# A change to a kernel

A Trainium2 kernel in raw Bass. Each change is traced through the code before it is run; then its result is given, and at the end why.

## The inputs

From the reference program:

~~~python
kernel_name = 'mk_recurrent_d2_jaxref_r8_5a5467'
~~~

The reference program's inputs, by name, type and shape:

~~~text
L0_attn_x: float32 [4, 256, 256]
L0_attn_wq: float32 [256, 256]
L0_attn_bq: float32 [256]
L0_attn_wk: float32 [256, 64]
L0_attn_bk: float32 [64]
L0_attn_wv: float32 [256, 64]
L0_attn_bv: float32 [64]
L0_attn_wo: float32 [256, 256]
L0_attn_bo: float32 [256]
L0_ffn_W_up: float32 [1024, 256]
L0_ffn_b_up: float32 [1024]
L0_ffn_W_down: float32 [128, 1024]
L0_ffn_b_down: float32 [128]
L0_ffn_W_q: float32 [1024, 128]
L0_ffn_keys: float32 [8, 45, 2, 64]
L0_ffn_down_embed: float32 [2048, 128]
L0_ffn_up_embed: float32 [2048, 256]
L1_attn_Wq: float32 [256, 256]
L1_attn_Wkv: float32 [256, 128]
L1_attn_Wo: float32 [256, 256]
L1_attn_bo: float32 [256]
L1_ffn_weight: int8 [256, 256]
L1_ffn_w_scale: float32 [256, 1]
L1_ffn_bias: float32 [256]
~~~

## The kernel

This version passes the check below. Parts that the changes do not touch are left out, as marked.

~~~python
import concourse.bass as bass
from concourse import mybir
from concourse.alu_op_type import AluOpType as ALU
from contextlib import ExitStack
F32 = mybir.dt.float32
BF16 = mybir.dt.bfloat16
F16 = mybir.dt.float16
I32 = mybir.dt.int32
U32 = mybir.dt.uint32
I8 = mybir.dt.int8
ACT = mybir.ActivationFunctionType
AX = mybir.AxisListType
P = 128
B, S, D = 4, 256, 256
# ... lines 15 to 26 left out
CLEARED_FROM = 64
# ... lines 28 to 55 left out
PE_PLAN = """
# ... lines 57 to 68 left out
    max0:1.28 max0:1.29 max0:1.30 max0:1.31 keep:2.0 norm1:0.0 add:0.23 qkv1:0.0 turnq:0.0 nm0:1.0 add:0.24 sim:2.0 sc0:1.0
    sc0:1.1 sc0:1.2 quant:0.0 sim:2.1 sc0:1.3 add:0.25 pv0:1.0 pv0:1.1 sc0:1.4 sc0:1.5 sc0:1.6 max1:0.0 sc0:1.7 max1:0.1 pv0:1.2
    sc0:1.8 pv0:1.3 sc0:1.9 sc0:1.10 max1:0.2 sc0:1.11 max1:0.3 pv0:1.4 sc0:1.12 pv0:1.5 sc0:1.13 sc0:1.14 max1:0.4 sc0:1.15
    pv0:1.6 sc0:1.16 add:0.26 pv0:1.7 sc0:1.17 sc0:1.18 sc0:1.19 max1:0.5 add:0.27 pv0:1.8 pv0:1.9 sc0:1.20 sc0:1.21 sc0:1.22
    max1:0.6 max1:0.7 sc0:1.23 max1:0.8 pv0:1.10 sc0:1.24 pv0:1.11 sc0:1.25 sc0:1.26 sc0:1.27 max1:0.9 max1:0.10 pv0:1.12
    pv0:1.13 add:0.28 sc0:1.28 sc0:1.29 sc0:1.30 max1:0.11 sc0:1.31 pv0:1.14 pv0:1.15 qkv0:2.0 add:0.29 nm1:0.0 ctx0:1.0 sc1:0.0
# ... lines 75 to 79 left out
    max0:2.31 keep:3.0 norm1:1.0 sim:3.0 add:0.40 nm0:2.0 qkv1:1.0 sc0:2.0 sc0:2.1 sc0:2.2 add:0.41 ctx1:0.0 sc0:2.3 pv0:2.0
# ... lines 81 to 83 left out
    sc0:2.28 max1:1.0 sc0:2.29 max1:1.1 pv0:2.13 sc0:2.30 pv0:2.14 sc0:2.31 max1:1.2 max1:1.3 add:0.45 pv0:2.15 max1:1.4
    qkv0:3.0 max1:1.5 ctx0:2.0 add:0.46 flip0:2.0 add:0.47 proj0:2.0 max1:1.6 max1:1.7 max0:3.0 max0:3.1 add:0.48 add:0.49
    max0:3.2 max0:3.3 max0:3.4 max0:3.5 max0:3.6 max0:3.7 add:0.50 max0:3.8 max0:3.9 max0:3.10 max0:3.11 max0:3.12 max0:3.13
    max0:3.14 add:0.51 max0:3.15 max1:1.8 max1:1.9 max0:3.16 max1:1.10 max1:1.11 max0:3.17 add:0.52 max0:3.18 max0:3.19
# ... lines 88 to 90 left out
    sc0:3.3 pv0:3.0 sc0:3.4 sc0:3.5 norm1:2.0 pv0:3.1 sc0:3.6 sc0:3.7 pv0:3.2 sc0:3.8 qkv1:2.0 add:0.56 pv0:3.3 sc0:3.9 sc0:3.10
    sc0:3.11 flip1:1.0 pv0:3.4 sc0:3.12 pv0:3.5 sc0:3.13 sc0:3.14 proj1:1.0 add:0.57 pv0:3.6 sc0:3.15 sc0:3.16 sc0:3.17 pv0:3.7
    sc0:3.18 add:0.58 sc0:3.19 pv0:3.8 sc0:3.20 sc0:3.21 max1:2.0 pv0:3.9 sc0:3.22 sc0:3.23 max1:2.1 pv0:3.10 sc0:3.24 sc0:3.25
    max1:2.2 pv0:3.11 add:0.59 pv0:3.12 sc0:3.26 sc0:3.27 sc0:3.28 max1:2.3 max1:2.4 sc0:3.29 max1:2.5 pv0:3.13 sc0:3.30
    pv0:3.14 sc0:3.31 max1:2.6 add:0.60 pv0:3.15 max1:2.7 max1:2.8 max1:2.9 max1:2.10 max1:2.11 turnq:2.0 add:0.61 ctx0:3.0
    nm1:2.0 quant:2.0 flip0:3.0 sc1:2.0 add:0.62 proj0:3.0 sc1:2.1 sc1:2.2 sc1:2.3 pv1:2.0 sc1:2.4 add:0.63 pv1:2.1 sc1:2.5
    sc1:2.6 sc1:2.7 pv1:2.2 sc1:2.8 pv1:2.3 sc1:2.9 sc1:2.10 sc1:2.11 pv1:2.4 norm1:3.0 pv1:2.5 qkv1:3.0 ctx1:2.0 flip1:2.0
    proj1:2.0 warm:3.0 max1:3.0 max1:3.1 max1:3.2 max1:3.3 max1:3.4 max1:3.5 max1:3.6 max1:3.7 max1:3.8 max1:3.9 max1:3.10 max1:3.11
# ... lines 99 to 101 left out
ACT_PLAN = """
    init:0.0 norm0:0.0 init:0.1 up:0.0 up:0.1 up:0.2 init:0.2 up:0.3 fold:0.0 down:0.0 sim:0.0 qkv0:0.0 texp:0.2 keep:0.0
    sim:0.1 texp:0.3 tanh:0.0 diag:0.0 tanh:0.1 texp:0.1 diag:0.1 tanh:0.2 diag:0.2 tanh:0.3 diag:0.3 tanh:0.4 diag:0.4
    norm0:1.0 tanh:0.5 diag:0.5 up:1.0 up:1.1 up:1.2 tanh:0.6 up:1.3 diag:0.6 tanh:0.7 diag:0.7 down:1.0 gate:0.0 tanh:0.8
    diag:0.8 tanh:0.9 diag:0.9 keep:1.0 tanh:0.10 nm0:0.0 sim:1.0 diag:0.10 sim:1.1 sc0:0.0 sc0:0.1 sc0:0.2 sc0:0.3 tanh:0.11
    sc0:0.4 sc0:0.5 sc0:0.6 diag:0.11 texp:1.0 sc0:0.7 sc0:0.8 sc0:0.9 sc0:0.10 sc0:0.11 tanh:0.12 sc0:0.12 sc0:0.13 sc0:0.14
    diag:0.12 sc0:0.15 tanh:0.13 sc0:0.16 sc0:0.17 diag:0.13 ev0:0.0 sc0:0.18 sc0:0.19 sc0:0.20 sc0:0.21 sc0:0.22 sc0:0.23
    texp:1.1 sc0:0.24 tanh:0.14 sc0:0.25 sc0:0.26 sc0:0.27 sc0:0.28 sc0:0.29 diag:0.14 sc0:0.30 sc0:0.31 tanh:0.15 diag:0.15
    ev0:0.1 qkv0:1.0 norm0:2.0 tanh:0.16 up:2.0 diag:0.16 up:2.1 flip0:0.0 tanh:0.17 up:2.2 diag:0.17 up:2.3 proj0:0.0 tanh:0.18
    gate:0.1 down:2.0 diag:0.18 tanh:0.19 diag:0.19 tanh:0.20 diag:0.20 tanh:0.21 diag:0.21 tanh:0.22 diag:0.22 tanh:0.23
    diag:0.23 keep:2.0 norm1:0.0 tanh:0.24 qkv1:0.0 diag:0.24 gate:1.0 turnq:0.0 nm0:1.0 tanh:0.25 sim:2.0 sc0:1.0 diag:0.25
    sc0:1.1 sc0:1.2 quant:0.0 sc0:1.3 sim:2.1 sc0:1.4 sc0:1.5 sc0:1.6 out1:0.0 sc0:1.7 sc0:1.8 tanh:0.26 sc0:1.9 sc0:1.10
    sc0:1.11 sc0:1.12 sc0:1.13 diag:0.26 sc0:1.14 sc0:1.15 tanh:0.27 texp:2.0 sc0:1.16 diag:0.27 ev0:1.0 sc0:1.17 sc0:1.18
    sc0:1.19 sc0:1.20 sc0:1.21 sc0:1.22 sc0:1.23 sc0:1.24 tanh:0.28 sc0:1.25 sc0:1.26 sc0:1.27 diag:0.28 sc0:1.28 tanh:0.29
    sc0:1.29 sc0:1.30 sc0:1.31 diag:0.29 ev0:1.1 qkv0:2.0 nm1:0.0 tanh:0.30 texp:2.1 sc1:0.0 sc1:0.1 sc1:0.2 diag:0.30 sc1:0.3
    tanh:0.31 flip0:1.0 sc1:0.4 diag:0.31 proj0:1.0 ev1:0.0 sc1:0.5 sc1:0.6 sc1:0.7 sc1:0.8 tanh:0.32 gate:1.1 diag:0.32 sc1:0.9
    sc1:0.10 sc1:0.11 tanh:0.33 ev1:0.1 diag:0.33 norm0:3.0 tanh:0.34 diag:0.34 up:3.0 up:3.1 tanh:0.35 up:3.2 diag:0.35 up:3.3
    tanh:0.36 diag:0.36 down:3.0 tanh:0.37 diag:0.37 tanh:0.38 diag:0.38 tanh:0.39 diag:0.39 gate:2.0 tanh:0.40 keep:3.0
    diag:0.40 norm1:1.0 sim:3.0 nm0:2.0 tanh:0.41 diag:0.41 qkv1:1.0 sc0:2.0 sc0:2.1 sc0:2.2 sc0:2.3 sc0:2.4 sc0:2.5 sc0:2.6
    sc0:2.7 texp:3.0 sc0:2.8 tanh:0.42 sc0:2.9 sc0:2.10 sc0:2.11 sc0:2.12 sc0:2.13 diag:0.42 sc0:2.14 sc0:2.15 tanh:0.43
    sc0:2.16 diag:0.43 sc0:2.17 sc0:2.18 sc0:2.19 ev0:2.0 sim:3.1 sc0:2.20 sc0:2.21 sc0:2.22 flip1:0.0 tanh:0.44 sc0:2.23
    sc0:2.24 sc0:2.25 diag:0.44 sc0:2.26 sc0:2.27 sc0:2.28 tanh:0.45 sc0:2.29 sc0:2.30 diag:0.45 sc0:2.31 ev0:2.1 tanh:0.46
    qkv0:3.0 texp:3.1 diag:0.46 tanh:0.47 diag:0.47 flip0:2.0 tanh:0.48 proj0:2.0 diag:0.48 tanh:0.49 gate:2.1 diag:0.49
    tanh:0.50 diag:0.50 tanh:0.51 diag:0.51 tanh:0.52 diag:0.52 nm1:1.0 tanh:0.53 diag:0.53 sc1:1.0 sc1:1.1 tanh:0.54 sc1:1.2
    sc1:1.3 diag:0.54 ev1:1.0 sc1:1.4 sc1:1.5 turnq:1.0 sc1:1.6 sc1:1.7 tanh:0.55 quant:1.0 sc1:1.8 diag:0.55 nm0:3.0 sc1:1.9
    sc1:1.10 sc1:1.11 out1:1.0 ev1:1.1 sc0:3.0 sc0:3.1 sc0:3.2 sc0:3.3 sc0:3.4 tanh:0.56 sc0:3.5 gate:3.0 norm1:2.0 sc0:3.6
    diag:0.56 sc0:3.7 sc0:3.8 qkv1:2.0 tanh:0.57 sc0:3.9 sc0:3.10 sc0:3.11 flip1:1.0 sc0:3.12 diag:0.57 sc0:3.13 sc0:3.14
    tanh:0.58 sc0:3.15 diag:0.58 sc0:3.16 sc0:3.17 ev0:3.0 sc0:3.18 sc0:3.19 sc0:3.20 sc0:3.21 tanh:0.59 sc0:3.22 sc0:3.23
    diag:0.59 sc0:3.24 sc0:3.25 sc0:3.26 sc0:3.27 sc0:3.28 tanh:0.60 sc0:3.29 diag:0.60 sc0:3.30 sc0:3.31 ev0:3.1 tanh:0.61
    diag:0.61 turnq:2.0 nm1:2.0 tanh:0.62 diag:0.62 quant:2.0 flip0:3.0 sc1:2.0 out1:2.0 tanh:0.63 proj0:3.0 sc1:2.1 diag:0.63
    sc1:2.2 sc1:2.3 sc1:2.4 ev1:2.0 gate:3.1 sc1:2.5 sc1:2.6 sc1:2.7 sc1:2.8 sc1:2.9 sc1:2.10 sc1:2.11 norm1:3.0 ev1:2.1
    qkv1:3.0 flip1:2.0 turnq:3.0 quant:3.0 nm1:3.0 out1:3.0 sc1:3.0 sc1:3.1 sc1:3.2 sc1:3.3 sc1:3.4 sc1:3.5 ev1:3.0 sc1:3.6
    sc1:3.7 sc1:3.8 sc1:3.9 sc1:3.10 sc1:3.11 ev1:3.1 flip1:3.0
"""
DVE_PLAN = """
    norm0:0.0 hs:0.0 hs:0.1 hs:0.2 hs:0.3 topv:0.2 topi:0.2 topp:0.2 topl:0.2 topv:0.3 topw:0.2 topi:0.3 topp:0.3 topl:0.3
    dots:0.0 split0:0.0 zs:0.0 topw:0.3 topv:0.1 acc:0.0 topi:0.1 dots:0.1 topp:0.1 zs:0.1 topl:0.1 acc:0.1 dots:0.2 max0:0.0
    max0:0.1 max0:0.2 zs:0.2 dots:0.3 acc:0.2 zs:0.3 max0:0.3 acc:0.3 max0:0.4 max0:0.5 max0:0.6 topw:0.1 dots:0.4 norm0:1.0
    zs:0.4 max0:0.7 acc:0.4 max0:0.8 dots:0.5 max0:0.9 zs:0.5 acc:0.5 hs:1.0 dots:0.6 hs:1.1 max0:0.10 hs:1.2 zs:0.6 max0:0.11
    hs:1.3 acc:0.6 max0:0.12 max0:0.13 dots:0.7 max0:0.14 zs:0.7 acc:0.7 max0:0.15 max0:0.16 mix:0.0 max0:0.17 max0:0.18
    dots:0.8 max0:0.19 max0:0.20 max0:0.21 zs:0.8 max0:0.22 acc:0.8 max0:0.23 max0:0.24 max0:0.25 dots:0.9 max0:0.26 max0:0.27
    max0:0.28 zs:0.9 max0:0.29 acc:0.9 max0:0.30 max0:0.31 nm0:0.0 dots:0.10 zs:0.10 acc:0.10 topv:1.0 topi:1.0 dots:0.11
    topp:1.0 zs:0.11 topl:1.0 acc:0.11 dots:0.12 topw:1.0 topv:1.1 zs:0.12 dots:0.13 acc:0.12 zs:0.13 topi:1.1 acc:0.13 topp:1.1
    dots:0.14 topl:1.1 zs:0.14 dots:0.15 acc:0.14 zs:0.15 topw:1.1 acc:0.15 norm0:2.0 dots:0.16 split0:1.0 over0:0.0 over0:0.1
    zs:0.16 acc:0.16 dots:0.17 hs:2.0 hs:2.1 zs:0.17 acc:0.17 hs:2.2 hs:2.3 res0:0.0 dots:0.18 mix:0.1 zs:0.18 acc:0.18 max0:1.0
    res0:0.1 max0:1.1 max0:1.2 dots:0.19 max0:1.3 max0:1.4 max0:1.5 zs:0.19 norm1:0.0 acc:0.19 dots:0.20 max0:1.6 max0:1.7
    max0:1.8 zs:0.20 max0:1.9 acc:0.20 max0:1.10 max0:1.11 max0:1.12 dots:0.21 max0:1.13 max0:1.14 max0:1.15 zs:0.21 max0:1.16
    acc:0.21 max0:1.17 max0:1.18 max0:1.19 dots:0.22 max0:1.20 max0:1.21 max0:1.22 zs:0.22 max0:1.23 acc:0.22 max0:1.24
    max0:1.25 max0:1.26 dots:0.23 max0:1.27 max0:1.28 max0:1.29 zs:0.23 max0:1.30 acc:0.23 max0:1.31 round1:0.0 dots:0.24
    mix:1.0 nm0:1.0 zs:0.24 acc:0.24 split1:0.0 dots:0.25 zs:0.25 acc:0.25 topv:2.0 out1:0.0 topi:2.0 dots:0.26 max1:0.0
    max1:0.1 topp:2.0 zs:0.26 dots:0.27 acc:0.26 zs:0.27 max1:0.2 acc:0.27 max1:0.3 max1:0.4 max1:0.5 topl:2.0 dots:0.28
    max1:0.6 max1:0.7 max1:0.8 zs:0.28 topw:2.0 acc:0.28 dots:0.29 max1:0.9 max1:0.10 topv:2.1 zs:0.29 max1:0.11 acc:0.29
    nm1:0.0 topi:2.1 dots:0.30 topp:2.1 split0:2.0 over0:1.0 over0:1.1 zs:0.30 dots:0.31 acc:0.30 zs:0.31 topl:2.1 acc:0.31
    res0:1.0 dots:0.32 mix:1.1 topw:2.1 zs:0.32 max0:2.0 acc:0.32 dots:0.33 norm0:3.0 zs:0.33 max0:2.1 acc:0.33 dots:0.34
    max0:2.2 res0:1.1 zs:0.34 max0:2.3 acc:0.34 norm1:1.0 dots:0.35 hs:3.0 hs:3.1 max0:2.4 zs:0.35 acc:0.35 hs:3.2 max0:2.5
    hs:3.3 dots:0.36 max0:2.6 zs:0.36 acc:0.36 dots:0.37 max0:2.7 max0:2.8 max0:2.9 zs:0.37 max0:2.10 acc:0.37 max0:2.11
    max0:2.12 max0:2.13 max0:2.14 dots:0.38 max0:2.15 max0:2.16 max0:2.17 zs:0.38 max0:2.18 acc:0.38 max0:2.19 max0:2.20
    max0:2.21 dots:0.39 max0:2.22 max0:2.23 max0:2.24 zs:0.39 max0:2.25 acc:0.39 max0:2.26 max0:2.27 max0:2.28 mix:2.0 dots:0.40
    max0:2.29 max0:2.30 max0:2.31 zs:0.40 nm0:2.0 acc:0.40 dots:0.41 topv:3.0 zs:0.41 topi:3.0 acc:0.41 topp:3.0 dots:0.42
    topl:3.0 zs:0.42 dots:0.43 acc:0.42 zs:0.43 over1:0.0 acc:0.43 over1:0.1 split1:1.0 dots:0.44 topw:3.0 topv:3.1 zs:0.44
    topi:3.1 acc:0.44 dots:0.45 fin1:0.0 zs:0.45 max1:1.0 acc:0.45 max1:1.1 max1:1.2 max1:1.3 round1:1.0 dots:0.46 max1:1.4
    topp:3.1 split0:3.0 over0:2.0 over0:2.1 zs:0.46 dots:0.47 acc:0.46 zs:0.47 max1:1.5 acc:0.47 dots:0.48 topl:3.1 zs:0.48
    max1:1.6 res0:2.0 acc:0.48 dots:0.49 max0:3.0 max0:3.1 mix:2.1 zs:0.49 max1:1.7 acc:0.49 res0:2.1 topw:3.1 dots:0.50
    max0:3.2 max0:3.3 zs:0.50 max0:3.4 acc:0.50 max0:3.5 max0:3.6 max0:3.7 dots:0.51 max0:3.8 max0:3.9 max0:3.10 zs:0.51
    max0:3.11 acc:0.51 max0:3.12 max0:3.13 max0:3.14 dots:0.52 max0:3.15 max1:1.8 max1:1.9 zs:0.52 max0:3.16 acc:0.52 max1:1.10
    max1:1.11 max0:3.17 nm1:1.0 max0:3.18 dots:0.53 max0:3.19 max0:3.20 zs:0.53 acc:0.53 max0:3.21 max0:3.22 max0:3.23 dots:0.54
    max0:3.24 max0:3.25 max0:3.26 zs:0.54 max0:3.27 acc:0.54 max0:3.28 max0:3.29 max0:3.30 max0:3.31 dots:0.55 nm0:3.0 zs:0.55
    acc:0.55 out1:1.0 norm1:2.0 dots:0.56 mix:3.0 over1:1.0 over1:1.1 zs:0.56 acc:0.56 dots:0.57 split1:2.0 zs:0.57 acc:0.57
# ... lines 170 to 176 stand in the diff
    x:0.0 weights:0.0 weights:0.1 weights:0.2 weights:0.3 ones:0.0 res:0.0 x:1.0 store0:0.0 stack0:0.0 x:2.0 x:3.0 store0:1.0
    stack0:1.0 res:1.0 store1:0.0 stack1:0.0 store0:2.0 stack0:2.0 res:2.0 store1:1.0 stack1:1.0 out:0.0 store0:3.0 stack0:3.0
    res:3.0 store1:2.0 stack1:2.0 out:1.0 store1:3.0 stack1:3.0 out:2.0 out:3.0
"""
PER_BATCH = {"norm0": 1, "up": CB // 2, "down": 1, "fold": 2, "sim": 2 * TT, "keep": 1, "qkv0": 2, "max0": H0, "nm0": 1,
             "ctx0": TT, "flip0": 1, "proj0": 1, "norm1": 1, "qkv1": 2, "turnq": 1, "quant": 1, "max1": UNITS[1], "nm1": 1,
             "ctx1": TT, "flip1": 1, "proj1": 1}
PER_CALL = dict({k: 1 for k in PER_BATCH}, fold=2, sim=2, qkv0=2, qkv1=2, ctx0=TT, ctx1=TT)
def pair_of(n):
    return n // 4, n % 4 // 2, n % 2
def quad_of(n):
    if n < QUADS[1]:
        return n, 0, 0
    k = n - QUADS[1]
    return 2 * (k // 4) + k % 2, 1, k % 4 // 2
def block_of(layer, a):
    n, first = (sum(1 for p, _ in PAIRS[layer] if p in of) for of in ((a,), range(a)))
    return slice(WIDTH[layer] * first, WIDTH[layer] * (first + n)), n
def read(plan):
    calls = []
    for word in plan.split():
        stage, at = word.split(":")
        b, n = at.split(".")
        calls.append((stage, int(b), int(n)))
    return calls
def before(calls, users):
    last, found = None, {}
    for call in calls:
        if call[0] in users:
            found[call], last = last, call
    return found
class Turns:
    def __init__(self, calls):
        self.bank, self.earlier, order = {}, {}, []
        for stage, b, n in calls:
            for k in range(PER_CALL.get(stage, 0)):
                use = stage, PER_BATCH[stage] * b + PER_CALL[stage] * n + k
                self.bank[use] = len(order) % TURNS
                self.earlier[use] = order[-TURNS] if len(order) >= TURNS else None
                order.append(use)
class Chain:
    def __init__(self, eng, sem):
        self.eng, self.sem, self.n = eng, sem, 0
    def mark(self, ins):
        self.n += 1
        ins.then_inc(self.sem, 1)
    def settle(self, but=0):
        self.eng.wait_ge(self.sem, self.n - but)
    def link(self, ins):
        self.mark(ins)
        self.settle()
def top_count(b, t):
    return 1 + max(n for n, (bb, k) in enumerate(TOPS) if bb == b and HEAD_SETS[k][0] == t)
def wait_from(eng, sem, value):
    if value > 0:
        eng.wait_ge(sem, value)
def build(nc, x, consts, w, tab, out):
    ctx = ExitStack()
    with ctx:
        def sb(name, shape, dt=F32):
            return ctx.enter_context(nc.sbuf_tensor(name, shape, dt))
        def pb(name, shape, dt=F32):
            return ctx.enter_context(nc.psum_tensor(name, shape, dt))
        def sem(name):
            return ctx.enter_context(nc.semaphore(name))
        def full(t):
            return t[tuple(slice(None) for _ in t.shape)]
        PE, ACTE, DVE, SP = read(PE_PLAN), read(ACT_PLAN), read(DVE_PLAN), read(SP_PLAN)
# ... lines 245 to 289 left out
        h2 = sb("h2", [P, 2, TT, PRIV])
        sims = sb("sims", [P, TT, 2, 2 * NH * NK])
        top = sb("top", [P, 2, FH, TOP])
        topi = sb("topi", [P, 2, FH, TOP], U32)
        topf = sb("topf", [P, 2, FH, TOP])
        best = sb("best", [P, FH, TOP])
        bestp = sb("bestp", [P, FH, TOP], U32)
        bestij = sb("bestij", [P, 2, FH, TOP], U32)
        bestf = sb("bestf", [P, 2, FH, TOP])
        hot = sb("hot", [P, 2 * FH, TOP, TOP])
        flat = hot[:, :, :, :].rearrange("p a b c -> p (a b c)")
        sums = flat[:, 0:FH * TOP * TOP].rearrange("p (h n) -> p h n", n=TOP * TOP)
        rest = flat[:, 0:(DC + 1) * S].rearrange("p (c t) -> p c t", t=S)
        zjunk = flat.rearrange("p (k n) -> p k n", n=PRIV)
        picked = sb("picked", [P, 2, FH * TOP])
        sdiff = sb("sdiff", [P, FH, TOP])
        sexp = sb("sexp", [P, FH, TOP])
        ssum = sb("ssum", [P, FH])
        wts = sb("wts", [P, 2, TT, FH, TOP])
        idx = sb("idx", [P, 2, TT, FH * TOP], I32)
        rows = sb("rows", [P, RING, TOP, ROW])
        wqf = rows[:, 0, :, :].rearrange("p k n -> p (k n)")[:, 0:2 * NH * PRIV].rearrange("p (c n) -> p c n", n=PRIV)
        keys = rows[:, 1, 0, :][:, 0:2 * NH * NK].rearrange("p (c k) -> p c k", k=NK)
        z = sb("z", [P, FACTORS, TOP])
        za = sb("za", [P, FACTORS, TOP])
        zt = sb("zt", [P, FACTORS, TOP])
        zs = sb("zs", [P, FACTORS, TOP])
        diag = sb("diag", [P, 2, ON_PE, P])
        acc = sb("acc", [P, 2, TT, D])
        mixed = sb("mixed", [P, D])
        gate0 = sb("gate0", [P, D])
        qk = sb("qk", [P, DC + 1, S])
        parts = sb("parts", [P, PARTS, DC + 1, S], BF16)
        stackq = [sb("stackq0", [P, H0, S], BF16), sb("stackq1", [P, H1, S], BF16)]
        stackk = [sb("stackk0", [P, KV0, S], BF16), sb("stackk1", [P, KV1, S], BF16)]
        scratchq = [nc.dram_tensor(f"scratchq{n}", (PARTS, P, DC, S), BF16, kind="Internal").ap() for n in range(2)]
        scratchk = [nc.dram_tensor(f"scratchk{n}", (PARTS, VD, S), BF16, kind="Internal").ap() for n in range(2)]
        v0 = sb("v0", [P, TT, (KV0 + 1) * WIN])
        v1 = sb("v1", [P, TT, KV1 * WIN])
        v0at = v0[:, :, 0:KV0 * WIN].rearrange("p t (g r) -> p t g r", r=WIN)[:, :, :, LEAD:LEAD + HD0]
        v0one = v0[:, :, 0:KV0 * WIN].rearrange("p t (g r) -> p t g r", r=WIN)[:, :, :, LEAD + HD0:LEAD + HD0 + 1]
        v1at = v1[:, :, :].rearrange("p t (g r) -> p t g r", r=WIN)[:, :, :, 0:HD1]
        v1one = v1[:, :, :].rearrange("p t (g r) -> p t g r", r=WIN)[:, :, :, HD1:HD1 + 1]
        nmax = [sb("nmax0", [P, TT, H0]), sb("nmax1", [P, TT, H1])]
        nmaxd = sb("nmaxd", [P, H1])
        nrest = picked[:, :, 0:H0]
        nparts = [sb("nparts0", [P, TT, PARTS, H0], BF16), sb("nparts1", [P, TT, PARTS, H1], BF16)]
        nmaxT = [sb("nmaxT0", [PARTS * H0, S], BF16), sb("nmaxT1", [PARTS * H1, S], BF16)]
        probs = sb("probs", [P, PROBS, TT * S])
        hs = sb("hs", [P, CB, S])
        rinv = sb("rinv", [P, TT, H0])
        ctxT = sb("ctxT", [P, OUT_BLOCKS, S])
        heads = sb("heads", [P, TT, D])
        headsT = sb("headsT", [P, DC, S])
        proj = sb("proj", [P, TT, D])
        gate1 = sb("gate1", [P, TT, D])
        xres = sb("xres", [P, TT, D])
        x1 = sb("x1", [P, 2, TT, D])
        qf = sb("qf", [P, TT, D])
        xn1, x1T = qf, headsT
        amax = sb("amax", [P, TT])
        qscale = sb("qscale", [P, TT])
        qb = sb("qb", [P, TT, D], BF16)
        qbT = sb("qbT", [P, DC, S], BF16)
        o16 = full(qb).bitcast(F16)
        turn = [pb(f"turn{n}", [P, 512]) for n in range(TURNS)]
        scores = pb("scores", [P, SCORES, 512])
        outs = pb("outs", [P, OUT_BLOCKS // 2 * S])
# ... lines 358 to 364 stand in the diff
        drained["ctx0"], drained["ctx1"] = heads_ready
        xn0_ready, hs_ready = sem("xn0_ready"), sem("hs_ready")
        sdiff_ready, sexp_ready, topk_done, wts_ready = sem("sdiff_ready"), sem("sexp_ready"), sem("topk_done"), sem("wts_ready")
        split_ready = [sem("split0_ready"), sem("split1_ready")]
        stored, stack_in = [sem("stored0"), sem("stored1")], [sem("stack0_in"), sem("stack1_in")]
        gathered = [sem(f"gathered{n}") for n in range(RING)]
        za_ready, zt_ready, zs_ready = sem("za_ready"), sem("zt_ready"), sem("zs_ready")
        diag_ready, up_done, acc_done, mixed_ready = sem("diag_ready"), sem("up_done"), sem("acc_done"), sem("mixed_ready")
        scores_ready = [sem("scores0_ready"), sem("scores1_ready")]
        nparts_ready = [sem("nparts0_ready"), sem("nparts1_ready")]
        nmax_in = [sem("nmax0_in"), sem("nmax1_in")]
        exp_done = [sem("exp0_done"), sem("exp1_done")]
        pv_done = [sem("pv0_done"), sem("pv1_done")]
        ctx_in = [sem("ctx0_in"), sem("ctx1_in")]
        gate_ready, x1_ready = sem("gate_ready"), sem("x1_ready")
        xn1_ready, qb_ready = sem("xn1_ready"), sem("qb_ready")
        o16_ready, gate1_ready, y_ready = sem("o16_ready"), sem("gate1_ready"), sem("y_ready")
        chain = sem("chain")
        loads = [(ups_in, [(ident, consts["ident"]), (wup, w["wup"]), (bup, w["bup"])]),
                 (sims_in, [(wdown, w["wdown"]), (bdown, w["bdown"]), (wqf, w["wqf"]), (keys, w["keys"]),
                            (iota8, consts["iota8"])]),
                 (att_in, [(wq0, w["wq0"]), (bq0, w["bq0"]), (wk0, w["wk0"]), (bk0, w["bk0"]),
                           (wv0, w["wv0"]), (bv0, w["bv0"])]),
                 (late_in, [(wo0, w["wo0"]), (bo0, w["bo0"]), (wq1, w["wq1"]), (wk1, w["wk1"]), (wv1, w["wv1"]),
                            (wo1, w["wo1"]), (bo1, w["bo1"]), (w8, w["w8"]), (wsc, w["wsc"]), (qbias, w["qbias"]),
                            (slopeq, consts["slopeq"]), (slopek, consts["slopek"]), (maskb, consts["maskb"]), (maskT, consts["maskT"])])]
        UPS_IN, SIMS_IN, ATT_IN, LATE_IN = (16 * len(tiles) for _, tiles in loads)
        STACK_IN = [16 * 2 * PARTS for _ in PAIRS]
        STORED = 32
        def tokens(t, b):
            return t[bass.ds(b, 1), :, :].rearrange("a (t p) d -> p (a t) d", p=P)
        block = ctx.enter_context(nc.Block())
        @block.sync
        def _(sp):
            def load_x(b, _):
                if b >= 1:
                    sp.wait_ge(xn0_ready, b)
                sp.dma_start(full(xnext), tokens(x, b)).then_inc(x_in, 16)
            def load_weights(_, n):
                arrived, tiles = loads[n]
                for tile, src in tiles:
                    dst = tile if isinstance(tile, bass.AP) else full(tile)
# ... lines 407 to 413 stand in the diff
                sp.dma_start(full(xres), tokens(x, b)).then_inc(xres_in, 16)
            def store_parts(layer, b):
                sp.wait_ge(split_ready[layer], b + 1)
                sp.dma_start(scratchq[layer].rearrange("a p c t -> p a c t"), parts[:, :, 0:DC, :]).then_inc(stored[layer], 16)
                sp.dma_start(scratchk[layer].rearrange("a p t -> p a t"), parts[0:VD, :, DC, :]).then_inc(stored[layer], 16)
            def load_stack(layer, b):
# ... lines 420 to 426 stand in the diff
                    src = scratchq[layer][a].rearrange("(d h) c t -> d (h c t)", d=hd)
                    dst = stackq[layer][r, :, :].rearrange("r h t -> r (h t)")
                    sp.dma_start(dst, src.unsqueeze(1).broadcast_to([hd, n, src.shape[1]]))\
                        .then_inc(stack_in[layer], 16)
                    src = scratchk[layer][0:n].rearrange("c (d g) t -> d c (g t)", d=hd)
                    sp.dma_start(stackk[layer][r, :, :].rearrange("r g t -> r (g t)"), src)\
                        .then_inc(stack_in[layer], 16)
            def store0(b, _):
                store_parts(0, b)
            def store1(b, _):
                store_parts(1, b)
            def stack0(b, _):
                load_stack(0, b)
            def stack1(b, _):
                load_stack(1, b)
            def store_out(b, _):
                sp.wait_ge(y_ready, b + 1)
                sp.dma_start(tokens(out, b), full(gate1)).then_inc(out_done, 16)
            stages = {"x": load_x, "weights": load_weights, "ones": load_ones, "res": load_res, "store0": store0,
                      "store1": store1, "stack0": stack0, "stack1": stack1, "out": store_out}
            for stage, b, n in SP:
                stages[stage](b, n)
# ... lines 449 to 462 stand in the diff
                for n, (bb, k) in enumerate(TOPS):
                    if bb == b and HEAD_SETS[k][:2] == (t, h):
                        pool.wait_ge(topk_done, n + 1)
                if g >= RING:
                    pool.wait_ge(up_done, g - RING + 1)
                    pool.wait_ge(acc_done, g - RING + 1)
                for c in range(TOP):
                    nc.gpsimd.indirect_dma_start(
                        rows[:, slot, c, :], None, tab,
                        bass.IndirectOffsetOnAxis(ap=idx[:, b % 2, t, TOP * h + c:TOP * h + c + 1], axis=0),
                    ).then_inc(gathered[slot], 16)
        @block.tensor
        def _(pe):
            mm = nc.tensor.matmul
            tr = nc.tensor.transpose
            handed = before(PE, ("pv0", "pv1"))
            def bank(stage, n):
                earlier = turns.earlier[stage, n]
                if earlier:
                    pe.wait_ge(drained[earlier[0]], earlier[1] + 1)
                return turn[turns.bank[stage, n]]
            def flip_tiles(ps, src, eye):
                for t in range(TT):
                    for c in range(DC):
                        ins = tr(ps[:, c * S + t * P:c * S + (t + 1) * P], src[:, t, c * P:(c + 1) * P], eye)
                return ins
            def norm0(b, _):
                if b == 0:
                    pe.wait_ge(ups_in, UPS_IN)
                pe.wait_ge(xn0_ready, b + 1)
                flip_tiles(bank("norm0", b), xn, full(ident)).then_inc(filled["norm0"], 1)
            def up(b, j):
                if j == 0:
                    pe.wait_ge(drained["norm0"], b + 1)
                ps = bank("up", CB // 2 * b + j)
                for a in range(2):
                    for c in range(DC):
                        ins = mm(ps[:, a * S:(a + 1) * S], wup[:, c, (2 * j + a) * P:(2 * j + a + 1) * P], xnT[:, c, :],
                                 start=(c == 0), stop=(c == DC - 1))
                ins.then_inc(filled["up"], 1)
            def down(b, _):
                if b == 0:
                    pe.wait_ge(sims_in, SIMS_IN)
                ps = bank("down", b)
                for cb in range(CB):
                    if cb % 2 == 0:
                        pe.wait_ge(hs_ready, CB // 2 * b + cb // 2 + 1)
                    ins = mm(ps[:, 0:S], wdown[:, cb, :], hs[:, cb, :], start=(cb == 0), stop=(cb == CB - 1))
                ins.then_inc(filled["down"], 1)
            def fold(_, n):
                pe.wait_ge(sims_in, SIMS_IN)
                banks = [bank("fold", 0), bank("fold", 1)]
                for c in range(2 * NH):
                    for par in range(2):
                        r = slice(KD * par, KD * par + KD)
                        ins = mm(banks[par][:, c * NK:(c + 1) * NK], wqf[r, c, :], keys[r, c, :], start=True, stop=True)
                ins.then_inc(filled["fold"], 2)
            def sim(b, t):
                if t == 0:
                    pe.wait_ge(drained["down"], b + 1)
                if b == 0 and t == 0:
                    pe.wait_ge(drained["fold"], 2)
                for par in range(2):
                    mm(bank("sim", 2 * TT * b + 2 * t + par)[:, 0:2 * NH * NK], h2T[:, t * P:(t + 1) * P], simw[:, par, :],
                       start=True, stop=True).then_inc(filled["sim"], 1)
            def keep(b, _):
                pe.wait_ge(drained["down"], b + 1)
                ps = bank("keep", b)
# ... lines 531 to 557 left out
            def norm1(b, _):
                pe.wait_ge(xn1_ready, b + 1)
                flip_tiles(bank("norm1", b), xn1, full(ident)).then_inc(filled["norm1"], 1)
            def qkv1(b, _):
                if b == 0:
                    pe.wait_ge(late_in, LATE_IN)
                pe.wait_ge(drained["norm1"], b + 1)
                qkv("qkv1", b, wq1, wk1, wv1, None, x1T)
            def turnq(b, _):
                if b == 0:
                    pe.wait_ge(halves, 2)
                pe.wait_ge(qb_ready, b + 1)
                flip_tiles(bank("turnq", b)[:, 0:S].bitcast(BF16), qb, full(identb)).then_inc(filled["turnq"], 1)
            def quant(b, _):
                if b == 0:
                    pe.wait_ge(halves, 3)
# ... lines 574 to 580 left out
            def max0(b, m):
# ... lines 582 to 584 left out
                for t in range(TT):
                    ins = mm(ps[:, t * S:(t + 1) * S], stackq[0][r, m, t * P:(t + 1) * P], stackk[0][r, m // QUAD, :],
                             start=True, stop=True)
                ins.then_inc(filled["max0"], 1)
            def max1(b, m):
                if m == 0:
                    if b == 0:
                        pe.wait_ge(late_in, LATE_IN)
                        pe.wait_ge(halves, 2)
                    pe.wait_ge(stack_in[1], STACK_IN[1] * (b + 1))
                u, tq, tk = quad_of(m)
                ps, q, k = bank("max1", UNITS[1] * b + m), slice(tq * P, (tq + 1) * P), slice(tk * P, (tk + 1) * P)
                each = ps[:, :].rearrange("p (j k) -> p j k", k=P)
                mm(each, slopek[:, 0, q], slopeq[:, QUAD * u:QUAD * (u + 1), k], start=True, stop=False)
                for j in range(QUAD):
                    ins = mm(ps[:, j * P:(j + 1) * P], stackq[1][:, QUAD * u + j, q], stackk[1][:, u, k], start=False,
# ... lines 601 to 603 left out
                ins.then_inc(filled["max1"], 1)
            def flip_maxima(layer, b):
                stage, rows_of = ("nm0", "nm1")[layer], PARTS * HEADS[layer]
                if b == 0:
                    pe.wait_ge(halves, 2)
# ... lines 609 to 623 left out
            def sc0(b, m):
                if m == 0:
                    if b == 0:
                        pe.wait_ge(ones_in, 16)
# ... lines 628 to 630 left out
                mm(scores[:, score_bank(0, UNITS[0] * b + m), :], stackk[0][:, u, kc * P:(kc + 1) * P], stackq[0][:, hd:hd + 2, :],
                   start=True, stop=True).then_inc(scores_ready[0], 1)
            def sc1(b, m):
# ... lines 634 to 639 left out
                ins = mm(to, stackk[1][:, u, k], stackq[1][:, hd, q], start=False, stop=tq != tk)
# ... lines 641 to 716 left out
            def warm(b, n):
                pe.wait_ge(mixed_ready, TT * (b + 1))
                for _ in range(WARM[n]):
                    mm(experts[:, :, :], full(identb), stackk[0][:, 0:TT, :], start=True, stop=True)
            stages = {"warm": warm, "norm0": norm0, "up": up, "down": down, "fold": fold, "sim": sim, "keep": keep, "qkv0": qkv0,
                      "max0": max0, "nm0": nm0, "sc0": sc0, "pv0": pv0, "ctx0": ctx0, "flip0": flip0, "proj0": proj0,
                      "norm1": norm1, "qkv1": qkv1, "turnq": turnq, "quant": quant, "max1": max1, "nm1": nm1, "sc1": sc1,
                      "pv1": pv1, "ctx1": ctx1, "flip1": flip1, "proj1": proj1, "add": add}
            for stage, b, n in PE:
                stages[stage](b, n)
        @block.scalar
        def _(act):
            fn = nc.scalar.activation
            handed = before(ACTE, ("norm1", "flip0", "flip1"))
            contexts = before(ACTE, ("ev0", "ev1"))
            projected = before(ACTE, ("qkv0", "qkv1"))
            def free_parts(taken, each, call):
                if call:
                    act.wait_ge(taken[int(call[0][3])], each * (call[1] + 1))
            def bank(stage, n):
                act.wait_ge(filled[stage], n + 1)
                return turn[turns.bank[stage, n]]
            def copy_out(stage, n, dst, cols=512):
                fn(dst, bank(stage, n)[:, 0:cols], ACT.Copy).then_inc(drained[stage], 1)
            def init(_, n):
                if n == 0:
                    act.wait_ge(ups_in, UPS_IN)
                    fn(bup_half[:, :], bup[:, :], ACT.Copy, scale=0.5).then_inc(halves, 1)
                elif n == 1:
                    act.wait_ge(att_in, ATT_IN)
                    fn(identb[:, :], ident[:, :], ACT.Copy)
                    fn(bq0s[:, :], bq0[:, :], ACT.Copy, scale=HD0 ** -0.5).then_inc(halves, 1)
                else:
                    act.wait_ge(late_in, LATE_IN)
                    fn(full(w8b), full(w8).bitcast(I8), ACT.Copy).then_inc(halves, 1)
            def norm0(b, _):
                wait_from(act, filled["up"], CB // 2 * b)
                wait_from(act, filled["qkv0"], 2 * b)
                copy_out("norm0", b, xnT[:, :, :])
            def up(b, j):
                if b == 0 and j == 0:
                    act.wait_ge(halves, 1)
                ps = bank("up", CB // 2 * b + j)
                wait_from(act, hs_ready, CB // 2 * b + j - 1)
                if j == 0:
                    wait_from(act, filled["down"], b)
                for a in range(2):
                    cb = 2 * j + a
                    fn(th_up[:, 2 * (j % 2) + a, :], ps[:, a * S:(a + 1) * S], ACT.Tanh, bias=bup_half[:, cb:cb + 1], scale=0.5)
                    ins = fn(hs[:, cb, :], ps[:, a * S:(a + 1) * S], ACT.Identity, bias=bup[:, cb:cb + 1])
                ins.then_inc(drained["up"], 1)
            def down(b, _):
                if b == 0:
                    act.wait_ge(sims_in, SIMS_IN)
                ps = bank("down", b)
                wait_from(act, filled["sim"], 2 * TT * b)
                wait_from(act, filled["keep"], b)
                fn(h2T[:, :], ps[:, 0:S], ACT.Identity, bias=bdown[:, 0:1], scale=0.5).then_inc(drained["down"], 1)
            def fold(_, n):
                for par in range(2):
                    copy_out("fold", par, simw[:, par, :], 2 * NH * NK)
            def sim(b, t):
                if b >= 1:
                    act.wait_ge(topk_done, top_count(b - 1, t))
                for par in range(2):
                    copy_out("sim", 2 * TT * b + 2 * t + par, sims[:, t, par, :], 2 * NH * NK)
            def keep(b, _):
                wait_from(act, za_ready, GROUPS * (b - 1))
                copy_out("keep", b, h2[:, b % 2, :, :], S)
            def texp(b, n):
                h = slice(*HEAD_SETS[n][1:])
                act.wait_ge(sdiff_ready, TOPS.index((b, n)) + 1)
                fn(sexp[:, h, :], sdiff[:, h, :], ACT.Exp).then_inc(sexp_ready, 1)
# ... lines 790 to 796 stand in the diff
                    fn(qk[:, a, :], ps[:, a * S:(a + 1) * S], ACT.Identity, bias=bq0s[:, a:a + 1], scale=HD0 ** -0.5)
                free_parts(stored, STORED, projected["qkv0", b, 0])
                for a in range(DC):
                    ins = fn(parts[:, 0, a, :], ps[:, a * S:(a + 1) * S], ACT.Identity, bias=bq0s[:, a:a + 1],
                             scale=HD0 ** -0.5)
                ins.then_inc(drained["qkv0"], 1)
                ps = bank("qkv0", 2 * b + 1)
                fn(qk[:, DC, :], ps[:, 0:S], ACT.Identity, bias=bk0[:, 0:1])
                fn(parts[:, 0, DC, :], ps[:, 0:S], ACT.Identity, bias=bk0[:, 0:1])
                wait_from(act, pv_done[0], PRODUCTS[0] * b)
                fn(v0at, ps[:, S:S + TT * VD].rearrange("p (t g d) -> p t g d", t=TT, d=HD0), ACT.Copy)\
                    .then_inc(drained["qkv0"], 1)
            def qkv1(b, _):
                ps = bank("qkv1", 2 * b)
                free_parts(split_ready, 1, projected["qkv1", b, 0])
                fn(qk[:, 0:DC, :], ps[:, :], ACT.Copy, scale=HD1 ** -0.5)
                free_parts(stored, STORED, projected["qkv1", b, 0])
                fn(parts[:, 0, 0:DC, :], ps[:, :], ACT.Copy, scale=HD1 ** -0.5).then_inc(drained["qkv1"], 1)
                ps = bank("qkv1", 2 * b + 1)
                fn(qk[:, DC, :], ps[:, 0:S], ACT.Copy)
                fn(parts[:, 0, DC, :], ps[:, 0:S], ACT.Copy)
                wait_from(act, pv_done[1], PRODUCTS[1] * b)
                fn(v1at, ps[:, S:S + TT * VD].rearrange("p (t g d) -> p t g d", t=TT, d=HD1), ACT.Copy)\
                    .then_inc(drained["qkv1"], 1)
            def free_headsT(call):
                if call:
                    stage, b, _ = call
                    reader, n = {"norm1": ("qkv1", 2 * (b + 1)), "flip0": ("proj0", b + 1), "flip1": ("proj1", b + 1)}[stage]
                    act.wait_ge(filled[reader], n)
            def norm1(b, _):
                free_headsT(handed["norm1", b, 0])
                copy_out("norm1", b, x1T[:, :, :])
            def flip0(b, _):
                free_headsT(handed["flip0", b, 0])
                copy_out("flip0", b, headsT[:, :, :])
            def flip1(b, _):
                free_headsT(handed["flip1", b, 0])
                copy_out("flip1", b, headsT[:, :, :])
            def proj0(b, _):
                wait_from(act, x1_ready, TT * b)
                copy_out("proj0", b, proj[:, :, :])
            def turnq(b, _):
                fn(qbT[:, :, :], bank("turnq", b)[:, 0:S].bitcast(BF16), ACT.Copy).then_inc(drained["turnq"], 1)
            def quant(b, _):
                copy_out("quant", b, qf[:, :, :])
            def out1(b, _):
                act.wait_ge(o16_ready, b + 1)
                wait_from(act, out_done, 16 * b)
                fn(gate1[:, :, :], o16[:, :, :], ACT.Tanh, scale=0.5).then_inc(gate1_ready, 1)
            def exponent(layer, n):
                at = nth[layer, n]
                act.wait_ge(scores_ready[layer], n + 1)
                if at >= PROBS:
                    other, k = scored[at - PROBS]
                    act.wait_ge(pv_done[other], k // AT_ONCE + 1)
                fn(probs[:, at % PROBS, :], scores[:, at % SCORES, :], ACT.Exp).then_inc(exp_done[layer], 1)
            def sc0(b, m):
                exponent(0, UNITS[0] * b + m)
            def sc1(b, m):
                exponent(1, UNITS[1] * b + m)
            def take_context(layer, b, half):
                earlier = contexts["ev0" if layer == 0 else "ev1", b, half]
                if half == 0 and earlier:
                    act.wait_ge(filled["ctx" + earlier[0][2]], TT * (earlier[1] + 1))
                act.wait_ge(pv_done[layer], PRODUCTS[layer] * b + (FIRST_HALF, PRODUCTS)[half][layer])
                fn(ctxT[:, OUT_BLOCKS // 2 * half:OUT_BLOCKS // 2 * (half + 1), :], outs[:, :], ACT.Copy).then_inc(ctx_in[layer], 1)
            def ev0(b, half):
                take_context(0, b, half)
            def ev1(b, half):
                take_context(1, b, half)
            def place_maxima(layer, b):
# ... lines 868 to 873 left out
                act.dma_start((stackq[0], slopeq)[layer][r:r + PARTS, :, :], full(nmaxT[layer])).then_inc(nmax_in[layer], 16)
# ... lines 875 to 894 left out
            stages = {"init": init, "norm0": norm0, "up": up, "down": down, "fold": fold, "sim": sim, "keep": keep, "texp": texp,
                      "qkv0": qkv0, "qkv1": qkv1, "norm1": norm1, "flip0": flip0, "flip1": flip1, "proj0": proj0,
# ... lines 897 to 901 left out
        def _(dve):
            v = nc.vector
            c = Chain(dve, chain)
            handed = before(DVE, ("over0", "over1"))
# ... lines 906 to 923 left out
            def norm0(b, _):
                dve.wait_ge(x_in, 16 * (b + 1))
                wait_from(dve, hs_ready, CB // 2 * b)
                normalise(xnext, xn).then_inc(xn0_ready, 1)
# ... lines 928 to 1011 left out
            def split1(b, _):
# ... lines 1013 to 1061 left out
            def max1(b, m):
                u, tq, tk = quad_of(m)
                dve.wait_ge(filled["max1"], UNITS[1] * b + m + 1)
                ps, hd = turn[turns.bank["max1", UNITS[1] * b + m]], slice(QUAD * u, QUAD * (u + 1))
                to = nmaxd[:, hd] if tk else nmax[1][:, tq, hd]
                v.tensor_reduce(to, ps[:, :].rearrange("p (j k) -> p j k", k=P), AX.X, ALU.max, negate=True)\
                    .then_inc(drained["max1"], 1)
            def split_maxima(layer, b):
                heads_of, to = HEADS[layer], nparts[layer]
                less = nrest[:, :, 0:heads_of]
                dve.wait_ge(drained[("max0", "max1")[layer]], UNITS[layer] * (b + 1))
# ... lines 1073 to 1083 left out
            def over(layer, b, t):
                stage, heads_of, d = ("ctx0", "ctx1")[layer], HEADS[layer], WIDTH[layer]
                earlier = handed[("over0", "over1")[layer], b, t]
# ... lines 1087 to 1100 left out
            def over1(b, t):
# ... lines 1102 to 1116 left out
            def norm1(b, _):
                dve.wait_ge(x1_ready, TT * (b + 1))
                normalise(x1[:, b % 2, :, :], xn1).then_inc(xn1_ready, 1)
            def round1(b, _):
# ... lines 1121 to 1124 left out
                dve.wait_ge(filled["norm1"], b + 1)
# ... lines 1126 to 1138 left out
            def fin1(b, _):
# ... lines 1140 to 1148 left out
            stages = {"norm0": norm0, "hs": hidden, "topv": top_values, "topi": top_index, "topp": top_pairs, "topl": top_lookup,
                      "topw": top_weights, "split0": split0, "split1": split1, "dots": dots, "zs": factors, "acc": add_up,
                      "max0": max0, "max1": max1, "nm0": nm0, "nm1": nm1, "over0": over0, "over1": over1, "mix": mix,
                      "res0": res0, "norm1": norm1, "round1": round1, "out1": out1, "fin1": fin1}
# ... lines 1153 to 1226 left out
~~~

## The check

Each version is built for the chip and then run in the instruction-level simulator with its race detector on. The run must end, and the outputs must be finite and agree with the reference within bounds. A version can fail by a data race, a semaphore race, a deadlock, NaN or inf, wrong values, a read of memory that it has not written, or a refusal by the build. The simulator fills memory that was never written with NaN and refuses most reads of bytes that still belong to an earlier tile.

## Change 1, to the kernel above

~~~diff
--- before.py
+++ after.py
@@ -170,7 +170,7 @@
     dots:0.58 fin1:1.0 zs:0.58 round1:2.0 acc:0.58 dots:0.59 max1:2.0 zs:0.59 acc:0.59 max1:2.1 max1:2.2 dots:0.60 max1:2.3
     max1:2.4 zs:0.60 max1:2.5 acc:0.60 max1:2.6 dots:0.61 max1:2.7 max1:2.8 max1:2.9 zs:0.61 acc:0.61 max1:2.10 max1:2.11
     nm1:2.0 dots:0.62 over0:3.0 over0:3.1 zs:0.62 acc:0.62 out1:2.0 dots:0.63 zs:0.63 acc:0.63 res0:3.0 mix:3.1 res0:3.1
-    norm1:3.0 split1:3.0 over1:2.0 over1:2.1 fin1:2.0 max1:3.0 max1:3.1 round1:3.0 max1:3.2 max1:3.3 max1:3.4 max1:3.5 max1:3.6
+    norm1:3.0 split1:3.0 over1:2.0 over1:2.1 fin1:2.0 round1:3.0 max1:3.0 max1:3.1 max1:3.2 max1:3.3 max1:3.4 max1:3.5 max1:3.6
     max1:3.7 max1:3.8 max1:3.9 max1:3.10 max1:3.11 nm1:3.0 out1:3.0 over1:3.0 over1:3.1 fin1:3.0
 """
 SP_PLAN = """
@@ -358,7 +358,7 @@
         experts = pb("experts", [P, TT, D])
         ups_in, sims_in, att_in, late_in = sem("ups_in"), sem("sims_in"), sem("att_in"), sem("late_in")
         x_in, xres_in, out_done, cleared = sem("x_in"), sem("xres_in"), sem("out_done"), sem("cleared")
-        halves, ones_in = sem("halves"), sem("ones_in")
+        halves, ones_in, stacks_cleared = sem("halves"), sem("ones_in"), sem("stacks_cleared")
         filled = {k: sem(f"filled_{k}") for k in PER_BATCH}
         heads_ready = [sem("heads0_ready"), sem("heads1_ready")]
         drained = {k: sem(f"drained_{k}") for k in PER_BATCH if k not in ("ctx0", "ctx1")}
@@ -407,7 +407,7 @@
                     sp.dma_start(dst, src).then_inc(arrived, 16)
             def load_ones(_, n):
                 r = MAX_AT[0]
-                sp.wait_ge(cleared, 1)
+                sp.wait_ge(stacks_cleared, 1)
                 sp.dma_start(stackk[0][r:r + PARTS, :, :], consts["ones"]).then_inc(ones_in, 16)
             def load_res(b, _):
                 wait_from(sp, x1_ready, TT * b)
@@ -420,7 +420,7 @@
                 hd = WIDTH[layer]
                 sp.wait_ge(stored[layer], STORED * (b + 1))
                 if layer == 0 and b == 0:
-                    sp.wait_ge(cleared, 1)
+                    sp.wait_ge(stacks_cleared, 1)
                 wait_from(sp, scores_ready[layer], UNITS[layer] * b)
                 for a in range(PARTS):
                     r, n = block_of(layer, a)
@@ -449,14 +449,14 @@
             sp.wait_ge(out_done, 16 * B)
         @block.gpsimd
         def _(pool):
-            nc.gpsimd.memset(stackk[0][CLEARED_FROM:P, :, :], 0.0)
-            nc.gpsimd.memset(stackq[0][CLEARED_FROM:P, :, :], 0.0).then_inc(cleared, 1)
-            pool.wait_ge(cleared, 1)
             nc.gpsimd.memset(full(v0), 0.0)
             nc.gpsimd.memset(full(v1), 0.0).then_inc(cleared, 1)
             pool.wait_ge(cleared, 2)
             nc.gpsimd.memset(v0one, 1.0)
             nc.gpsimd.memset(v1one, 1.0).then_inc(cleared, 1)
+            pool.wait_ge(xn0_ready, 1)
+            nc.gpsimd.memset(stackk[0][CLEARED_FROM:P, :, :], 0.0)
+            nc.gpsimd.memset(stackq[0][CLEARED_FROM:P, :, :], 0.0).then_inc(stacks_cleared, 1)
             for g in range(B * GROUPS):
                 b, s = g // GROUPS, g % GROUPS
                 t, h, slot = s // FH, s % FH, g % RING
@@ -790,7 +790,7 @@
             def qkv0(b, _):
                 if b == 0:
                     act.wait_ge(halves, 2)
-                    act.wait_ge(cleared, 3)
+                    act.wait_ge(cleared, 2)
                 ps = bank("qkv0", 2 * b)
                 free_parts(split_ready, 1, projected["qkv0", b, 0])
                 for a in range(DC):
~~~

### Trace

1. The diff, hunk by hunk.
   - `DVE_PLAN`: `round1:3.0` moves from after `max1:3.1` to before `max1:3.0`. It touches DVE order around `filled["norm1"]`, `filled["max1"]` and the turn banks of those stages.
   - Semaphores: a new one, `stacks_cleared`, beside `halves` and `ones_in`.
   - `load_ones`: the wait changes from `cleared` at 1 to `stacks_cleared` at 1. It guards the DMA into `stackk[0][r:r + PARTS]`.
   - `load_stack`, layer 0, b 0: the same change of wait, guarding DMAs into `stackq[0]` and `stackk[0]`.
   - GpSimd: the memsets of `stackk[0]` and `stackq[0]` move after the `v0`/`v1` memsets and behind `pool.wait_ge(xn0_ready, 1)`. They now increment `stacks_cleared`. The line `pool.wait_ge(cleared, 1)` goes.
   - ACT `qkv0`, b 0: the wait on `cleared` falls from 3 to 2.

2. DVE order. Does moving `round1:3.0` earlier create a cycle? A printed line near `round1` is `dve.wait_ge(filled["norm1"], b + 1)`; most of its body is left out. In `PE_PLAN`, `norm1:3.0` is followed by `qkv1:3.0`, `ctx1:2.0`, `flip1:2.0`, `proj1:2.0`, `warm:3.0` and only then `max1:3.0`. The PE fills norm1 before it needs any drain of `max1:3.x`. In DVE order, `norm1:3.0` and `split1:3.0` still precede `round1:3.0`, and so do `over1:2.0`, `over1:2.1` and `fin1:2.0`. Can the PE's `max1:3.0` be blocked by the move? Its layer-1 stack wait depends on `split_ready[1]`, whose stage precedes `round1` in both orders. Could ACT's `quant:3.0` or `turnq:3.0` be starved? `turnq` on the PE waits on `qb_ready`, which an earlier `round1` can only help as far as the printed lines show. Nothing printed makes this hunk fail. The left-out lines of `round1` cannot be judged further.

3. Count of `cleared` before the change. The Pool stream was: memset of `stackk`, memset of `stackq` with +1 (value 1), wait 1, memset of `v0`, memset of `v1` with +1 (value 2), `pool.wait_ge(cleared, 2)`, memset of `v0one`, memset of `v1one` with +1 (value 3). Every wait was met by an increment issued earlier on the same queue. The ACT wait of 3 meant that the ones were written.

4. Count of `cleared` after the change. The Pool stream begins with
   - `nc.gpsimd.memset(full(v0), 0.0)`, no increment, value 0;
   - `nc.gpsimd.memset(full(v1), 0.0).then_inc(cleared, 1)`, value 1;
   - `pool.wait_ge(cleared, 2)`, a context line left unchanged;
   - `nc.gpsimd.memset(v0one, 1.0)`;
   - `nc.gpsimd.memset(v1one, 1.0).then_inc(cleared, 1)`, which would bring the value to 2.
   
   At the third line one increment has been made. The second stands behind the wait, in the same engine's instruction stream. The question is whether anything else can raise `cleared` to 2.

5. Other increments of `cleared`. The printed SP stages only wait on it in the old version, and in the new one they wait on `stacks_cleared`. ACT's `qkv0` only waits. The constants give a check on the left-out lines: the old ACT wait was 3, exactly the Pool's three increments, and the new one is 2, exactly the Pool's two. An increment elsewhere that could land before it might already have let `pool.wait_ge(cleared, 1)` pass too early in the version that passes. The stacks' increment is now on `stacks_cleared` and the Pool reaches it only later. So `cleared` stays at 1.

6. Following the stall. The Pool never passes `pool.wait_ge(cleared, 2)`. It never reaches `pool.wait_ge(xn0_ready, 1)`, the stack memsets, or the `indirect_dma_start` loop. `stacks_cleared` stays 0, so SP stops at `sp.wait_ge(stacks_cleared, 1)` in `load_ones` (plan entry `ones:0.0`), after `x:0.0` and the four `weights`. The later entries `res:0.0` and `x:1.0` never issue. ACT reaches `qkv0:0.0` and stops at `act.wait_ge(cleared, 2)` with the value at 1. The DVE and the PE stop in turn. `out_done` never gets to `16 * B`. The Trainium skill's page on debugging hangs names an unsatisfiable set of semaphore waits as a usual cause of a kernel-level hang; this is one.

7. The new wait on `xn0_ready`, taken as if the Pool reached it. Would it close a second cycle? `xn0_ready` is raised by DVE `norm0:0.0`, first in `DVE_PLAN`, which waits on other engines only through `x_in` at 16 and an empty `hs_ready` wait. SP issues `x:0.0` before everything. No cycle there. SP, held at `ones:0.0` by `stacks_cleared`, would resume once the memsets end.

8. Memory order of the moved memsets, again as if reached. The writers of those bytes are `load_ones` and `load_stack`, both behind `stacks_cleared` at 1, and the nmax DMA on ACT at a later stage, whose body is partly left out. The `.then_inc` sits on the `stackq` memset only, with the `stackk` memset ahead of it on the same queue, the same pairing the passing code used with `cleared`. Each Q7 core takes its own 16 partitions of every instruction and signals after its share, and the instruction completes when all eight have. The increment therefore follows the `stackk` writes on those cores. The operands are legal as well: plain SBUF memsets on GpSimd with the same slices as before.

9. Does any earlier fault come before the stall? Up to the Pool's wait, only the two zero memsets run there, and nothing touches `v0` or `v1` before ACT's `qkv0`, which itself blocks. The build has one more semaphore, against the 256 on the core, of which some are reserved. No race or NaN read arises from the changed lines before progress stops.

10. Weighing. The decrement of the ACT threshold from 3 to 2 was carried out, but the Pool's own threshold stayed at 2 while the increments ahead of it fell from two to one. The wait can be met only by an instruction behind it in the same stream, so the stall is certain on every schedule. The DVE move and the `xn0_ready` wait show no fault of their own. The forecast is a deadlock at `pool.wait_ge(cleared, 2)`.

Verdict before the run: it deadlocks (chance of passing: 2 in 100).

### Result

The version deadlocked.

~~~text
DeadlockException: Deadlock detected!
simulate(): machine quiescent with 41 timeline(s) still parked — deadlock:
  core 0 I-1953: parked on SemWait { wait: SyncWait { sync_type: semaphore, id: 140, ant_name: Some("drained_qkv0"), wait_mode: sem_ge_imm, wait_value: Some(1), wait_reg: None }, receive_overhead_ns: 29 }
  core 0 I-197: parked on SemWait { wait: SyncWait { sync_type: semaphore, id: 107, ant_name: Some("cleared"), wait_mode: sem_ge_imm, wait_value: Some(2), wait_reg: None }, receive_overhead_ns: 35 }
  core 0 I-4313: parked on SemWait { wait: SyncWait { sync_type: semaphore, id: 107, ant_name: Some("cleared"), wait_mode: sem_ge_imm, wait_value: Some(2), wait_reg: None }, receive_overhead_ns: 4 }
[cut]
~~~

## Trying a fix

Step 4 found it. The two timelines parked on `cleared` at 2 fit `pool.wait_ge(cleared, 2)` and ACT's `act.wait_ge(cleared, 2)`; `drained_qkv0` at 1 follows from ACT. The list is cut after three of 41. The Pool's threshold must be 1; ACT's 2 is right.

~~~diff
--- before.py
+++ after.py
@@ -452,5 +452,5 @@
             nc.gpsimd.memset(full(v0), 0.0)
             nc.gpsimd.memset(full(v1), 0.0).then_inc(cleared, 1)
-            pool.wait_ge(cleared, 2)
+            pool.wait_ge(cleared, 1)
             nc.gpsimd.memset(v0one, 1.0)
             nc.gpsimd.memset(v1one, 1.0).then_inc(cleared, 1)
~~~

The `v1` memset supplies the 1 that the Pool awaits, and the ones memsets bring ACT's 2. `xn0_ready` needs only `x:0.0`, and its second increment needs `x:1.0`, which SP issues after `stacks_cleared`, so that wait is not racy. The risk is a second fault hidden by the stall: a left-out wait on `cleared`, or a left-out access that relied on the early stack clear or on the old place of `round1:3.0`. Passing is likely. Chance of passing: 88 in 100.

The patched version failed with a data race.

~~~text
RaceCondition: Serialization hazard (Pool instruction with Q7 core 4 writing SBUF partitions 64-79 then Pool instruction with Q7 core 0 writing SBUF partitions 64-79): the earlier instruction is Pool instruction #8 and engine Pool is only synchronized with Pool instructions through #6 when the current instruction issues; two Q7 cores both reading, or both writing, the same 16 SBUF partitions at the same time can corrupt data and hang the Pool engine (seen on trn2 hardware). Make the Pool engine wait for the earlier instruction's completion before it issues the current one.
Earlier instruction:
I-198 :  PL Memset out=[dt.float32@v1_set+16:[[256, 128], [32, 8]]] mode=Const constant=1065353216  update:S[cleared]++1
Current instruction:
I-200 :  PL Memset wait:S[xn0_ready]>=1 out=[dt.bfloat16@stackk0_set+131072:[[2048, 64], [1, 2048]]] mode=Const constant=0 
~~~

### A second try, on top of the first

The first try ended the deadlock; the Pool now reaches the moved memsets, where a fault that the stall hid shows. I-198 is the `v1one` memset, started at partition 0, so core 4 writes partitions 64-79. I-200 clears `stackk[0]` from `CLEARED_FROM`, 64, so there core 0 writes them. Between the two stands only `pool.wait_ge(xn0_ready, 1)`, which says nothing of I-198. The change set this off by moving the stack memsets last: before it, the now deleted `pool.wait_ge(cleared, 1)` parted the two core mappings. The repair waits for `cleared` at 2 ahead of the stack memsets. After them the gather loop follows with no wait on them, where formerly only memsets from partition 0 preceded it; a likely second such place, so `stacks_cleared` at 1 is awaited there.

~~~diff
--- before.py
+++ after.py
@@ -455,7 +455,9 @@
             nc.gpsimd.memset(v0one, 1.0)
             nc.gpsimd.memset(v1one, 1.0).then_inc(cleared, 1)
+            pool.wait_ge(cleared, 2)
             pool.wait_ge(xn0_ready, 1)
             nc.gpsimd.memset(stackk[0][CLEARED_FROM:P, :, :], 0.0)
             nc.gpsimd.memset(stackq[0][CLEARED_FROM:P, :, :], 0.0).then_inc(stacks_cleared, 1)
+            pool.wait_ge(stacks_cleared, 1)
             for g in range(B * GROUPS):
                 b, s = g // GROUPS, g % GROUPS
~~~

Both increments of `cleared` stand ahead of the wait for 2, and the increment of `stacks_cleared` ahead of its wait, so neither can stall. The two stack memsets start at the same partition and keep one core mapping. The gathers now start only after the clears have landed. What remains is a left-out access to the stacks or `cleared`, or an effect of the earlier `round1:3.0`; nothing printed points to one, so passing is likely. Chance of passing: 88 in 100.

The patched version passed the check.

The run confirms both waits together; the patched version was not run on a chip. `pool.wait_ge(cleared, 2)` cures the reported hazard. The wait on `stacks_cleared` is more order than the message asks for. "formerly only memsets from partition 0 preceded it" is false: the stack memsets preceded it too, with `pool.wait_ge(cleared, 1)` behind them.

## Why change 1 failed

Two rules decide the case. The first comes from the code: a wait must not exceed the increments that can occur without passing it. Before the change, the `stackq[0]` memset supplied the increment of `cleared` that the Pool's wait for 2 lacked afterwards. A chip would hang too: the Trainium skill's page on debugging hangs lists unsatisfiable semaphore waits as a usual cause. This was not run on one.

The second governs the fault that the stall hid. In a Pool compute instruction the Q7 cores are counted from the operand's start partition, so operands that start at different partitions can give the same 16 partitions to two cores. The Trainium skill's page on the GPSIMD engine states that consecutive Pool instructions are not a barrier between cores. The hazard is real on trn2.

The trace in hindsight. Steps 4 and 5 decided the first fault: one increment ahead of a wait for 2, and no printed increment elsewhere. Step 5 leaned partly on left-out lines and on thresholds matching the counts 3 and 2.

Step 2 has one slip: "`norm1:3.0` is followed by `qkv1:3.0`". In `PE_PLAN`, `pv1:2.5` stands between them. It does not alter the finding.

The trace missed the second fault. Step 8 took the moved memsets as if reached and said that "Each Q7 core takes its own 16 partitions of every instruction", but compared only the two stack memsets, which start at the same partition. As a fixed mapping the quoted sentence is false: core 0 writes partitions 0-15 in the `v1one` memset and 64-79 in the `stackk` memset. It did not set them against the `v1one` memset now ahead of them, nor did step 3 note that the old `pool.wait_ge(cleared, 1)` also kept the two core mappings apart. The first try's forecast did not name this risk either.

The patched version keeps the moved `round1:3.0`, the `xn0_ready` wait and the moved stack memsets. The simulator therefore accepts the move that step 2 left open, and found no cycle through `xn0_ready`, as step 7 held.

To carry over. When an increment is moved from a shared counting semaphore to a new one, recount every remaining wait on the old semaphore, including those in the incrementing engine's own stream, against the increments that can occur without passing that wait.
